# A change to a kernel

A Trainium2 kernel in raw Bass. Each change is traced through the code before it is run; then its result is given, and at the end why.

## The inputs

From the reference program:

~~~python
kernel_name = 'mk_flamingo_gated_d4_seqx_r8_f17b95'
~~~

The reference program's inputs, by name, type and shape:

~~~text
x: float32 [16, 64, 128]
ctx_1024: float32 [16, 64, 128]
mask_BxS_ff1: float32 [16, 64]
mask_BxS2_ik0: int32 [16, 64]
g_xattn: float32 [4]
g_ffn: float32 [4]
L0_ffn_gate_w: float32 [8, 128]
L0_ffn_gate_b: float32 [8]
L0_ffn_w1: float32 [8, 128, 512]
L0_ffn_b1: float32 [8, 512]
L0_ffn_w2: float32 [8, 512, 128]
L0_ffn_b2: float32 [8, 128]
L1_xattn_wq: float32 [128, 128]
L1_xattn_bq: float32 [128]
L1_xattn_wk: float32 [128, 128]
L1_xattn_bk: float32 [128]
L1_xattn_wv: float32 [128, 128]
L1_xattn_bv: float32 [128]
L1_xattn_wo: float32 [128, 128]
L1_xattn_bo: float32 [128]
L1_ffn_Wg: float32 [8, 128]
L1_ffn_W1: float32 [8, 352, 128]
L1_ffn_W2: float32 [8, 128, 352]
L1_ffn_W3: float32 [8, 352, 128]
L2_xattn_Ws: float32 [128, 128]
L2_xattn_W: float32 [128, 128]
L2_xattn_w: float32 [128, 1]
L2_xattn_b: float32 [1, 128]
L2_xattn_Wcw: float32 [1, 128]
L2_xattn_bcw: float32 [1]
L2_xattn_Wcb: float32 [1, 128]
L2_xattn_bcb: float32 [1]
L2_ffn_Wg: float32 [16, 128]
L2_ffn_W1: float32 [16, 128, 128]
L2_ffn_b1: float32 [16, 128]
L2_ffn_W2: float32 [16, 128, 128]
L2_ffn_b2: float32 [16, 128]
L2_ffn_W3: float32 [16, 128, 128]
L2_ffn_b3: float32 [16, 128]
L3_xattn_W_q: float32 [128, 128]
L3_xattn_W_k: float32 [128, 128]
L3_xattn_W_v: float32 [128, 128]
L3_xattn_W_o: float32 [128, 128]
L3_ffn_shared_up: float32 [1, 128, 512]
L3_ffn_shared_down: float32 [1, 512, 128]
L3_ffn_routed_up: float32 [8, 128, 512]
L3_ffn_routed_down: float32 [8, 512, 128]
L3_ffn_router_w: float32 [128, 8]
~~~

## The kernel

This version passes the check below. Parts that the changes do not touch are left out, as marked.

~~~python
from contextlib import ExitStack
import numpy as np
import concourse.bass as bass
from concourse import mybir
F32 = mybir.dt.float32
F32R = mybir.dt.float32r
BF16 = mybir.dt.bfloat16
I32 = mybir.dt.int32
ACT = mybir.ActivationFunctionType
ALU = mybir.AluOpType
AX = mybir.AxisListType.X
P = 128
B, S = 16, 64
T = B * S
TILES = T // P
HALF = T // 2
HT = TILES // 2
HEADS, HD = 16, 8
PAIRS = B // 2
EPS = 1e-5
DECAY = 0.9
NEG = -1e30
# ... lines 23 to 40 left out
    def run(self, eng, body):
        body(0)
        if self.loop_end > 1:
            with eng.Fori(1, self.loop_end) as it:
                body(it)
        for it in range(max(self.loop_end, 1), self.bodies):
            body(it)
MOES = [
    Moe(0, 8, 512, False, 2, 2, biases=5),
    Moe(1, 8, 352, True, 2, 2),
    Moe(2, 16, 128, True, 4, 4, biases=3),
    Moe(3, 9, 512, False, 2, 2, routed=8),
]
PACKS = {
    "p_first": {"gates": (8,), "ident": (P,), "cen": (P,)},
    "p_attn1": {"rope": (4, S), "hmask": (4,), "rmask": (4,), "abias": (7,), "attn1": (6, P), "wg0": (8,), "gb0": (8,)},
    "p_rest": {"attn3": (6, P), "wg1": (8,), "wg2": (16,), "before": (4, 4), "wg3": (8,), "l2w": (2, P), "l2pad": (63,), "l2uv": (2, 158), "l2b": (3,),
               "perm": (P,)},
    "p_bf16": {"ident16": (P,), "sel8": (8, P), "sel16": (16, P)},
}
def bcast(ap, dim, count):
    shape = list(ap.shape)
    return ap.unsqueeze(dim).broadcast_to(shape[:dim] + [count] + shape[dim:])
def flamingo(nc, a, out):
    ctx = ExitStack()
    with ctx:
        def sb(name, shape, dt=F32):
            return ctx.enter_context(nc.sbuf_tensor(name, shape, dt))
        def sem(name):
            return ctx.enter_context(nc.semaphore(name))
# ... lines 71 to 73 left out
        n_lo = sb("n_lo", [P, T], F32R)
        xc = sb("xc", [P, T])
        sq = sb("sq", [P, T])
        diag = sb("diag", [P, T])
        ctxT = sb("ctxT", [P, T])
        kT = [sb("kT1", [P, T]), sb("kT3", [P, T])]
        vblk = [sb("vblk1", [P, B, 8, 18]), sb("vblk3", [P, B, 8, 18])]
        txt = sb("txt", [P, T])
        uv = sb("uv", [P, 2, S])
        work = sb("work", [P, 12 * T])
        wslot = max(m.width * m.unroll for m in MOES)
        w_f32 = sb("w_f32", [P, wslot])
# ... lines 86 to 105 left out
        rope, hmask, rmask, perm = packed["rope"], packed["hmask"], packed["rmask"], packed["perm"]
        wqk1, wqk3, abias, l2w = packed["attn1"], packed["attn3"], packed["abias"], packed["l2w"]
        l2pad, l2uvpad, l2b = packed["l2pad"], packed["l2uv"], packed["l2b"]
        ident16, sel = packed["ident16"], {8: packed["sel8"], 16: packed["sel16"]}
        wg, gb0 = [packed[f"wg{m.layer}"] for m in MOES], packed["gb0"]
# ... lines 111 to 113 left out
        minus_half = sb("minus_half", [P, TILES])
        qmask = sb("qmask", [P, S], I32)
        mbias = sb("mbias", [P, 2, S])
        var_eps = sb("var_eps", [P, TILES])
        rstd = sb("rstd", [P, TILES])
        rt = {k: sb(f"rt_{k}", [P, TILES * 16]) for k in ("lg", "cur", "e", "top8", "above", "equal", "rank", "chosen", "w")}
        rt_m = sb("rt_m", [P, 4, 4 * TILES])
        gsp = sb("gsp", [P, TILES, 3 * 16], BF16)
        gT = sb("gT", [P, T], BF16)
        mx = sb("mx", [P, 2, HEADS])
        rsum = sb("rsum", [P, 2, HEADS])
        ao = sb("ao", [P, 2, P])
        st2 = sb("st2", [P, 6, 8])
        ps = ctx.enter_context(nc.psum_tensor("ps", [P, 8, 512], F32))
        kexp = work[:, 0:4 * T].rearrange("p (b h k) -> p b h k", b=B, h=4)
        q_rows = work[:, 4 * T:8 * T].rearrange("p (r t) -> p r t", r=4)
        s_sub = work[:, 8 * T:10 * T].rearrange("p (r c) -> p r c", r=2)
        p_exp, p_tr = y_g, g_sb
        qT, aoT = xc, sq
        SCB = (2, 0)
        DOTS = (6, 5)
        KBANK = ((6, 6), (0, 2))
        VBANK = (6, 0)
        sums = work[:, 0:6 * T].rearrange("p (r c) -> p r c", r=3)
        tanhs = work[:, 6 * T:12 * T].rearrange("p (r c) -> p r c", r=3)
        in_x, in_ctx = sem("in_x"), sem("in_ctx")
        in_pack = {name: sem(f"in_{name}") for name in (*PACKS, "mask")}
        consts = sem("consts")
        tg_ready, zeros = sem("tg_ready"), sem("zeros")
        dve_link, pool_link = sem("dve_link"), sem("pool_link")
        x_done = [sem("x_done0"), sem("x_done1")]
        ln = {k: sem(f"ln_{k}") for k in ("mean", "xc", "sq", "var", "eps", "rstd", "diag", "bc", "n", "hi", "lo")}
        pre = {k: sem(f"pre_{k}") for k in ("kv", "scan", "proj", "k", "v", "vcp", "txt", "txtcp", "uv", "uvcp", "wo")}
        at = {k: sem(f"at_{k}") for k in ("q", "qT", "q_rows_lo", "q_rows_hi", "kexp", "sc", "max", "sub", "exp", "tr", "trcp", "pv", "ao", "aot", "aocp", "proj")}
        x2 = {k: sem(f"x2_{k}") for k in ("feat", "fb", "sumA", "sumB", "tanh", "dot", "soft", "exp", "wb", "tw", "d", "bc")}
        once = {k: sem(f"rt_{k}") for k in ("logit", "cur", "e", "w", "gsp", "gtr", "gT")}
        mo = [{k: sem(f"m{m.layer}_{k}") for k in ["g_full", "gcp", "hid", "act", "hi", "h_ready", "h_used", "gate", "acc", "whu", "whd", "wlu", "wld"]
              + ["mul"] * m.gated + ["xn"] * (m.layer == 3)} for m in MOES]
        w_in = [[sem(f"w{m.layer}_in{u}") for u in range(m.unroll)] for m in MOES]
        s_out = sem("s_out")
        def route_view(name, width):
            return rt[name][:, 0:TILES * width].rearrange("p (c e) -> p c e", e=width)
        def linker(eng, s):
            count = [0]
            def link(ins):
                count[0] += 1
                ins.then_inc(s, 1)
                eng.wait_ge(s, count[0])
            return link
        def half(t):
            return slice(t * HALF, (t + 1) * HALF)
        def gate_parts(m, eng, link):
            E = m.routed
            w = route_view("w", E)
            part = [gsp[:, :, r * E:(r + 1) * E] for r in range(3)]
            eng.wait_ge(once["w"], m.layer + 1)
            link(eng.tensor_copy(part[0], w))
            link(eng.tensor_tensor(w, w, part[0], ALU.subtract))
            link(eng.tensor_copy(part[1], w))
            link(eng.tensor_tensor(w, w, part[1], ALU.subtract))
            eng.tensor_copy(part[2], w).then_inc(once["gsp"], 1)
        POOL_SUMS = [g for g in range(2 * B) if (g % 3 == 2 if g < 12 else g % 2 == 1)]
        def sum_of(g):
            b, f = g // 2, (g // 2) * S + 32 * (g % 2)
            return (sums[:, g % 3].rearrange("p (f s) -> p f s", s=S), bcast(xc[:, f:f + 32], 2, S), bcast(txt[:, b * S:(b + 1) * S], 1, 32))
        block = ctx.enter_context(nc.Block())
        @block.sync
        def _(sp):
            sp.dma_start(x[:, :], a["xT"]).then_inc(in_x, 16)
            sp.dma_start(packed["p_first"][:, :], a["p_first"]).then_inc(in_pack["p_first"], 16)
            sp.dma_start(ctxT[:, :], a["ctxT"]).then_inc(in_ctx, 16)
            sp.dma_start(packed["p_attn1"][:, :], a["p_attn1"]).then_inc(in_pack["p_attn1"], 16)
            sp.dma_start(packed["p_rest"][:, :], a["p_rest"]).then_inc(in_pack["p_rest"], 16)
            def load(m, u, e):
                dst = w_f32[:, u * m.width:(u + 1) * m.width]
                src = a[f"w{m.layer}"][bass.ds(e, 1)].rearrange("e p w -> (e p) w")
                sp.dma_start(dst, src).then_inc(w_in[m.layer][u], 16)
            for m in MOES:
                if m.layer:
                    sp.wait_ge(mo[m.layer - 1]["wld"], MOES[m.layer - 1].experts)
                for u in range(m.unroll):
                    load(m, u, u)
                if m.layer == 0:
                    sp.dma_start(packed["p_bf16"][:, :].bitcast(mybir.dt.uint16), a["p_bf16"]).then_inc(in_pack["p_bf16"], 16)
                    sp.dma_start(qmask[:, :], a["mask_rows"]).then_inc(in_pack["mask"], 16)
                def body(it):
                    for u in range(m.unroll):
                        if not isinstance(it, int) or (it + 1) * m.unroll + u < m.experts:
                            sp.wait_ge(mo[m.layer]["wld"], it * m.unroll + u + 1)
                            load(m, u, (it + 1) * m.unroll + u)
                m.run(sp, body)
            for t in range(2):
                sp.wait_ge(x_done[t], 8)
                sp.dma_start(out[:, half(t)], x[:, half(t)]).then_inc(s_out, 16)
            sp.wait_ge(s_out, 32)
        @block.tensor
        def _(pe):
            def keep_busy(count, bank):
                for _ in range(count):
                    pe.matmul(ps[:, bank], ident16, sel[8].rearrange("p e c -> p (e c)")[:, 0:HALF], start=True, stop=True)
            def norm_mean(j, t):
                if j:
                    pe.wait_ge(x_done[t], j)
                pe.matmul(ps[:, t], cen_w, x[:, half(t)], start=True, stop=True).then_inc(ln["mean"], 1)
            def norm_var(j, t):
                pe.wait_ge(ln["sq"], 2 * j + t + 1)
                for i in range(HT):
                    c = t * HT + i
                    mm = pe.matmul(ps[:, 2 + t, i:i + 1], sq[:, c * P:(c + 1) * P], var_w[:, :], start=True, stop=True)
                mm.then_inc(ln["var"], 1)
            def norm_spread(j, t):
                pe.wait_ge(ln["diag"], 2 * j + t + 1)
                pe.matmul(ps[:, 4 + t], ones_w[:, :], diag[:, half(t)], start=True, stop=True).then_inc(ln["bc"], 1)
            def logits(m, t):
                E = m.routed
                pe.wait_ge(ln["n"], 2 * (2 * m.layer + 1) + t + 1)
                for c in range(t * HT, (t + 1) * HT):
                    mm = pe.matmul(ps[:, 6, c * E:(c + 1) * E], n[:, c * P:(c + 1) * P], wg[m.layer], start=True, stop=True)
                mm.then_inc(once["logit"], 1)
            def norm(j, between=None):
# ... lines 234 to 243 left out
                for t in range(2):
                    norm_spread(j, t)
                pe.wait_ge(ln["xc"], 2 * j + 2)
            def norm_rest(j):
                keep_busy(2, 3)
                norm_mean(j, 1)
                keep_busy(3, 3)
                if j != 5:
                    norm_spread(j, 0)
                norm_var(j, 1)
                logits(MOES[j // 2], 0)
                keep_busy(4, 7)
                norm_spread(j, 1)
                pe.wait_ge(ln["xc"], 2 * j + 2)
            def prepare_keys(i, t):
                w, bank = (wqk1, wqk3)[i], KBANK[i][t]
                pe.matmul(ps[:, bank], w[:, 2], ctxT[:, half(t)], start=True, stop=True)
                pe.matmul(ps[:, bank + 1], w[:, 3], ctxT[:, half(t)], start=True, stop=True).then_inc(pre["proj"], 1)
            def prepare_values(i, q, part=None):
                w, r = (wqk1, wqk3)[i], 4 * i + q
                if q >= 2 and not part:
                    pe.wait_ge(pre["vcp"], r - 1)
                for b in range(4 * q + 2 * (part or 0), 4 * q + (2 if part == 0 else 4)):
                    for h2 in range(2):
                        mm = pe.matmul(ps[h2 * S:(h2 + 1) * S, VBANK[i] + q % 2, (b % 4) * P:(b % 4 + 1) * P],
                                       ctxT[:, b * S:(b + 1) * S], w[:, 4], start=True, stop=True)
                if part != 0:
                    mm.then_inc(pre["v"], 1)
            def prepare_text():
                for t in range(2):
                    pe.matmul(ps[:, 6 + t], l2w[:, 0], ctxT[:, half(t)], start=True, stop=True).then_inc(pre["txt"], 1)
            def prepare_weighted(r, part):
                for b in range(B // 2 * part, B // 2 * (part + 1)):
                    mm = pe.matmul(ps[:, 7, r * S:(r + 1) * S], l2uvpad[:, r, 30 - 2 * b:30 - 2 * b + P], ctxT[:, b * S:(b + 1) * S],
                                   start=(b == 0), stop=(b == B - 1))
                if part:
                    mm.then_inc(pre["uv"], 1)
            def attention(i):
                w = (wqk1, wqk3)[i]
                for t in range(2):
                    pe.wait_ge(ln["n"], 2 * (2, 6)[i] + t + 1)
                    if t == 1:
                        pe.wait_ge(ln["n"], 2 * (2, 6)[i] + 2)
                    pe.matmul(ps[:, 4 * t], w[:, 0], n[:, half(t)], start=True, stop=True)
                    pe.matmul(ps[:, 4 * t + 1], w[:, 1], n[:, half(t)], start=True, stop=True).then_inc(at["q"], 1)
                if i == 0:
                    prepare_values(0, 2)
                    prepare_values(0, 3)
                base = PAIRS * i
                def scores(p):
# ... lines 294 to 299 left out
                    for r in range(4):
                        cols = slice(256 * (r % 2), 256 * (r % 2) + 256)
                        for b in range(2):
                            c = p * P + b * S
                            mm = pe.matmul(ps[b * S:(b + 1) * S, SCB[p % 2] + r // 2, cols], q_rows[:, r, c:c + S],
                                           kexp[:, 2 * p + b], start=True, stop=True)
                    mm.then_inc(at["sc"], 1)
                def turn(p):
                    g = base + p
                    pe.wait_ge(at["exp"], g + 1)
                    if p == 0:
                        pe.wait_ge(at["qT"], 2 * i + 2)
                    for hp in range(8):
                        if hp % 4 == 0 and g:
                            pe.wait_ge(at["trcp"], 2 * g - 1 + hp // 4)
                        mm = pe.transpose(ps[:, 4 + hp // 4, (hp % 4) * P:(hp % 4 + 1) * P],
                                          p_exp[:, p % 2, hp * P:(hp + 1) * P], ident)
                        if hp % 4 == 3:
                            mm.then_inc(at["tr"], 1)
                def values(p):
                    g = base + p
                    if g:
                        pe.wait_ge(at["ao"], g)
                    for hp in range(8):
                        if hp % 4 == 0:
                            pe.wait_ge(at["trcp"], 2 * g + 1 + hp // 4)
                        for b in range(2):
                            mm = pe.matmul(ps[b * S:(b + 1) * S, 6, hp * 18:(hp + 1) * 18],
                                           p_tr[:, p % 2, hp * P + b * S:hp * P + (b + 1) * S],
                                           vblk[i][:, 2 * p + b, hp], start=True, stop=True)
                    mm.then_inc(at["pv"], 1)
                def turn_out(p):
                    g = base + p
                    pe.wait_ge(at["ao"], g + 1)
                    if g:
                        pe.wait_ge(at["aocp"], g)
                    if p == HT:
                        pe.wait_ge(x_done[0], (3, 7)[i])
                    pe.transpose(ps[:, 7, 0:P], ao[:, p % 2], ident).then_inc(at["aot"], 1)
                def project(t):
                    pe.wait_ge(at["aocp"], base + HT * (t + 1))
                    pe.wait_ge(pre["wo"], i + 1)
                    pe.matmul(ps[:, 7], w[:, 5], aoT[:, half(t)], start=True, stop=True).then_inc(at["proj"], 1)
                scores(0)
                scores(1)
                for p in range(PAIRS):
                    turn(p)
                    if p + 2 < PAIRS:
                        scores(p + 2)
                    if p == PAIRS - 1:
                        norm_mean((3, 7)[i], 0)
                    if p == HT + 2:
                        turn_out(HT)
                    values(p)
                    if p == HT + 1:
                        project(0)
                    elif p:
                        turn_out(p - 1)
                norm_var((3, 7)[i], 0)
                turn_out(PAIRS - 1)
                project(1)
            def weights_out(t, r):
                pe.wait_ge(x2["d"], 2 * t + r + 1)
                pe.matmul(ps[:, (0, 6)[t] + r], ones_w[:, :], (diag, sq)[r][:, half(t)], start=True, stop=True).then_inc(x2["bc"], 1)
            def pair_sums():
                pe.wait_ge(pre["txtcp"], 2)
                for t in range(2):
                    pe.wait_ge(ln["n"], 2 * 4 + t + 1)
                    pe.matmul(ps[:, t], l2w[:, 1], n[:, half(t)], start=True, stop=True).then_inc(x2["feat"], 1)
                for g in range(2 * B):
                    if g in (4, 5):
                        prepare_keys(1, g - 4)
                    if 8 <= g < 16:
                        if g == 8:
                            pe.wait_ge(pre["k"], 4)
                        prepare_values(1, (g - 8) // 2, g % 2)
                    if 16 <= g < 20:
                        prepare_weighted((g - 16) // 2, g % 2)
                    if g == 29:
                        pe.wait_ge(pre["vcp"], 8)
                    if g in (29, 30):
                        weights_out(0, g - 29)
                    pe.wait_ge(x2["tanh"], g + 1)
                    for q in range(4):
                        mm = pe.matmul(ps[32 * q:32 * q + 32, DOTS[g // B]], l2pad[:, 31 - g:63 - g],
                                       tanhs[:, g % 3, q * 512:(q + 1) * 512], start=(g % B == 0), stop=(g % B == B - 1))
                    mm.then_inc(x2["dot"], 1)
                norm_mean(5, 0)
                norm_var(5, 0)
                keep_busy(8, 3)
                norm_spread(5, 0)
                keep_busy(4, 3)
                for r in range(2):
                    weights_out(1, r)
            def moe(m):
                s, L = mo[m.layer], m.layer
                j, N, U, E = 2 * L + 1, m.n, m.unroll, m.routed
                def wap(w, u, lo, size, rows=P):
                    return w[0:rows, u * m.width + lo:u * m.width + lo + size]
                def products(dst, u, lo, size, rows, hi, low, first=True, last=True):
                    passes = [(w_hi, hi), (w_hi, low), (w_lo, hi)]
                    for c, (wt, mv) in enumerate(passes):
                        for i in range(len(dst)):
                            mm = pe.matmul(dst[i], wap(wt, u, lo, size, rows), mv[i],
                                           start=(first and c == 0), stop=(last and c == 2))
                    return mm
                def up(it, k):
                    u, sl, step = (k // N) % U, k % 2, it * m.steps + k
# ... lines 408 to 438 left out
                def spread(it, k):
                    e = it * U + k // N
                    if isinstance(it, int) and e == 0:
                        pe.wait_ge(once["gT"], m.layer + 1)
                    else:
                        pe.wait_ge(s["gcp"], e)
                    for t in range(2):
                        mm = pe.matmul(ps[:, 6 + t], sel[E][:, bass.ds(e, 1)].rearrange("p a c -> p (a c)"), gT[:, half(t)], start=True, stop=True)
                    mm.then_inc(s["g_full"], 1)
                if L == 0:
# ... lines 449 to 457 left out
                def turn_gates():
                    if L == 0:
                        pe.wait_ge(in_pack["p_bf16"], 16)
                    pe.wait_ge(once["gsp"], L + 1)
                    for c in range(TILES):
                        mm = pe.transpose(ps[0:3 * E, 7].bitcast(BF16)[:, c * P:(c + 1) * P], gsp[:, c, 0:3 * E], ident16)
                    mm.then_inc(once["gtr"], 1)
# ... lines 465 to 488 left out
            def second_keys():
                pe.wait_ge(pre["k"], 1)
                prepare_keys(0, 1)
# ... lines 492 to 507 left out
        def _(act):
            def norm_square(j, t):
                act.wait_ge(ln["mean"], 2 * j + t + 1)
                act.activation(sq[:, half(t)], ps[:, t], ACT.Square).then_inc(ln["sq"], 1)
            def norm_copy(j, t):
                act.copy(xc[:, half(t)], ps[:, t]).then_inc(ln["xc"], 1)
            def norm_high(j, t):
                act.wait_ge(ln["n"], 2 * j + t + 1)
                act.copy(n_hi[:, half(t)], n[:, half(t)]).then_inc(ln["hi"], 1)
            def norm(j):
                for t in range(2):
                    norm_square(j, t)
                for t in range(2):
                    norm_copy(j, t)
                if j % 2:
                    for t in range(2):
                        norm_high(j, t)
            def norm_rest(j):
                norm_square(j, 1)
                norm_copy(j, 1)
                for t in range(2):
                    norm_high(j, t)
            def split_hi(m, it, k):
# ... lines 531 to 535 left out
                o = u * m.width
                act.copy(w_hi[:, o:o + m.up], w_f32[:, o:o + m.up]).then_inc(s["whu"], 1)
                if m.biases:
                    act.copy(w_hi[:, o + m.up:o + m.split], w_f32[:, o + m.up:o + m.split])
                    if not (isinstance(it, int) and e < U):
                        act.wait_ge(s["gate"], m.gates * (e - U + 1))
                    act.copy(w_bias[:, u, 0:m.biases], w_f32[:, o + m.split:o + m.width]).then_inc(s["whd"], 1)
                else:
                    act.copy(w_hi[:, o + m.up:o + m.split], w_f32[:, o + m.up:o + m.split]).then_inc(s["whd"], 1)
            def first_weights(m):
                if m.layer:
                    act.wait_ge(mo[m.layer - 1]["h_used"], MOES[m.layer - 1].down_total)
                for u in range(m.unroll):
                    split_hi(m, 0, u)
            def prepare_text():
                for t in range(2):
                    act.wait_ge(pre["txt"], t + 1)
                    act.copy(txt[:, half(t)], ps[:, 6 + t]).then_inc(pre["txtcp"], 1)
            def attention(i):
                base = PAIRS * i
                def out_copy(p):
                    act.wait_ge(at["aot"], base + p + 1)
                    if i == 0:
                        ins = act.activation(aoT[:, p * P:(p + 1) * P], ps[:, 7, 0:P], ACT.Identity, bias=abias[:, 6:7])
                    else:
                        ins = act.copy(aoT[:, p * P:(p + 1) * P], ps[:, 7, 0:P])
                    ins.then_inc(at["aocp"], 1)
                for t in range(2):
# ... lines 564 to 567 left out
                for p in range(PAIRS):
# ... lines 569 to 571 left out
                    act.activation(p_exp[:, p % 2], s_sub[:, p % 2], ACT.Exp).then_inc(at["exp"], 1)
                    if p >= 2:
                        out_copy(p - 2)
                    for hh in range(2):
                        act.wait_ge(at["tr"], 2 * (base + p) + hh + 1)
                        if base + p >= 2:
                            act.wait_ge(at["pv"], base + p - 1)
                        act.copy(p_tr[:, p % 2, half(hh)], ps[:, 4 + hh]).then_inc(at["trcp"], 1)
                    if p == PAIRS - 1:
                        norm_square((3, 7)[i], 0)
                out_copy(PAIRS - 2)
                norm_copy((3, 7)[i], 0)
                out_copy(PAIRS - 1)
            def softmax_exp(t):
                act.wait_ge(x2["soft"], t + 1)
                act.activation(h_act[:, 0, 0:512], h_act[:, 1, 0:512], ACT.Exp).then_inc(x2["exp"], 1)
            def weights_tanh(t):
                act.wait_ge(x2["wb"], t + 1)
                for r in range(2):
                    act.activation(st2[:, 4 + r], st2[:, 2 + r], ACT.Tanh, bias=l2b[:, 1 + r:2 + r]).then_inc(x2["tw"], 1)
            def pair_sums():
                for g in range(2 * B):
                    if g == 20:
                        softmax_exp(0)
                    if g == 26:
                        weights_tanh(0)
                    of_pool = len([p for p in POOL_SUMS if p <= g])
                    if g in POOL_SUMS:
                        act.wait_ge(x2["sumB"], of_pool)
                    else:
                        act.wait_ge(x2["sumA"], g + 1 - of_pool)
                    if g >= 3:
                        act.wait_ge(x2["dot"], g - 2)
                    act.activation(tanhs[:, g % 3], sums[:, g % 3], ACT.Tanh).then_inc(x2["tanh"], 1)
                norm_square(5, 0)
                norm_copy(5, 0)
                softmax_exp(1)
                weights_tanh(1)
            def moe(m):
                s, L = mo[m.layer], m.layer
                N, U, E = m.n, m.unroll, m.routed
                if L == 2:
                    act.wait_ge(once["logit"], 2 * (m.layer + 1))
                    act.activation(route_view("e", E), ps[:, 6, 0:TILES * E].rearrange("p (c e) -> p c e", e=E), ACT.Sigmoid).then_inc(once["e"], 1)
                else:
                    act.wait_ge(once["cur"], (1, 2, 0, 3)[m.layer])
                    act.activation(route_view("e", E), route_view("cur", E), ACT.Exp).then_inc(once["e"], 1)
                def hidden(it, k):
                    step, sl = it * m.steps + k, k % 2
                    act.wait_ge(s["hid"], step + 1)
                    if m.biases and k % N == 0:
                        act.wait_ge(s["whd"], it * U + k // N + 1)
                    if not (isinstance(it, int) and step < 2):
                        act.wait_ge(s["h_ready"], step - 1)
                    if m.gated:
                        size = m.chunks[(k % N) // 2][1]
                        kw = {"bias": w_bias[:, (k // N) % U, 0:1]} if L == 2 else {}
                        act.activation(h_act[0:size, sl, 0:HALF], ps[0:size, 2 * sl], ACT.Silu, **kw).then_inc(s["act"], 1)
                    else:
                        kw = {"bias": w_bias[:, (k // N) % U, k % N:k % N + 1]} if L == 0 else {}
                        act.activation(h_act[:, sl], ps[:, 2 * sl:2 * sl + 2].rearrange("p a c -> p (a c)"), ACT.Gelu, **kw).then_inc(s["act"], 1)
                def high(it, k):
                    step, sl, size = it * m.steps + k, k % 2, m.chunks[(k % N) // 2][1]
                    act.wait_ge(s["mul"], step + 1)
                    if not (isinstance(it, int) and step < 2):
                        act.wait_ge(s["h_used"], step - 1)
                    act.copy(h_hi[0:size, sl, 0:HALF], h_act[0:size, sl, 0:HALF]).then_inc(s["hi"], 1)
                def gates(it, k):
                    e = it * U + k
                    act.wait_ge(s["g_full"], e + 1)
                    if not (isinstance(it, int) and e < 2):
                        act.wait_ge(s["gate"], m.gates * (e - 1))
                    act.copy(g_sb[:, k % 2], ps[:, 6:8].rearrange("p a c -> p (a c)")).then_inc(s["gcp"], 1)
                def copy_gates():
                    act.wait_ge(once["gtr"], L + 1)
                    act.wait_ge(zeros, 1)
                    act.copy(gT[0:3 * E, :], ps[0:3 * E, 7].bitcast(BF16)).then_inc(once["gT"], 1)
                lag = 4 if m.act_high else 3
                def after(it, k):
                    if isinstance(it, int) and it == 0 and k == N and L != 2:
                        copy_gates()
                    e = (k - 1) // N if (k - 1) % N == N - 1 else None
                    if e is not None and not (isinstance(it, int) and not 0 <= it * U + e < E):
                        gates(it, e)
                    e = (k - lag) // N if (k - lag) % N == N - 1 else None
                    if e is not None and not (isinstance(it, int) and not U <= it * U + e + U < m.experts):
                        split_hi(m, it, e + U)
                def body(it):
                    for k in range(m.steps):
                        if isinstance(it, int) and it == 0 and k == 2 and L == 2:
                            copy_gates()
                        if not isinstance(it, int) or it * m.steps + k < m.total:
                            hidden(it, k)
                            if m.act_high and not (isinstance(it, int) and it == 0 and k == 0):
                                high(it, k - 1)
                        after(it, k)
# ... lines 668 to 673 left out
            act.wait_ge(in_pack["p_first"], 16)
            act.activation(tg, tg, ACT.Tanh).then_inc(tg_ready, 1)
            act.wait_ge(in_ctx, 16)
            act.activation(diag[:, :], ctxT[:, :], ACT.Square).then_inc(pre["kv"], 1)
# ... lines 678 to 698 left out
        def _(dve):
            link = linker(dve, dve_link)
            def norm_eps(j, t):
                dve.wait_ge(ln["var"], 2 * j + t + 1)
                dve.tensor_scalar(var_eps[:, t * HT:(t + 1) * HT], ps[:, 2 + t, 0:HT], EPS, None, ALU.add).then_inc(ln["eps"], 1)
            def norm_diag(j, t):
                dve.wait_ge(ln["rstd"], 2 * j + t + 1)
                dve.tensor_tensor(diag[:, half(t)].rearrange("p (c k) -> p c k", k=P), bcast(ident, 1, HT),
                                  bcast(rstd[:, t * HT:(t + 1) * HT], 2, P), ALU.mult).then_inc(ln["diag"], 1)
            def norm_out(j, t):
                dve.wait_ge(ln["bc"], 2 * j + t + 1)
                dve.wait_ge(ln["xc"], 2 * j + t + 1)
                dve.tensor_tensor(n[:, half(t)], xc[:, half(t)], ps[:, 4 + t], ALU.mult).then_inc(ln["n"], 1)
            def norm_low(j, t):
                dve.wait_ge(ln["hi"], 2 * (j // 2) + t + 1)
                dve.tensor_tensor(n_lo[:, half(t)], n[:, half(t)], n_hi[:, half(t)].bitcast(F32), ALU.subtract).then_inc(ln["lo"], 1)
            def norm(j, between=None):
                for step in (norm_eps, norm_diag, norm_out) + (norm_low,) * (j % 2):
                    if between and step is norm_out:
                        between()
                    for t in range(2):
                        step(j, t)
            def norm_rest(j):
                if j != 5:
                    norm_diag(j, 0)
                    norm_out(j, 0)
                norm_eps(j, 1)
                norm_low(j, 0)
                norm_diag(j, 1)
                norm_out(j, 1)
                norm_low(j, 1)
            def rotate(dst, t, banks, tab, bias):
                v = dst[:, half(t)].rearrange("p (b s) -> p b s", s=S)
                tmp = y_g[:, t, 0:HALF].rearrange("p (b s) -> p b s", s=S)
                b0 = abias[:, bias:bias + 1] if bias is not None else 0.0
                b1 = abias[:, bias + 1:bias + 2] if bias is not None else 0.0
                dve.scalar_tensor_tensor(v, ps[:, banks].rearrange("p (b s) -> p b s", s=S), b0, bcast(rope[:, tab], 1, 8), ALU.add, ALU.mult)
                link(dve.scalar_tensor_tensor(tmp, ps[:, banks + 1].rearrange("p (b s) -> p b s", s=S), b1, bcast(rope[:, tab + 1], 1, 8), ALU.add, ALU.mult))
                return dve.tensor_tensor(v, v, tmp, ALU.add)
            def prepare_keys(i, t):
                dve.wait_ge(pre["proj"], 2 * i + t + 1)
                rotate(kT[i], t, KBANK[i][t], 2, 2 if i == 0 else None).then_inc(pre["k"], 1)
            def prepare_values(i, q):
                r = 4 * i + q
                dve.wait_ge(pre["v"], r + 1)
                if r == 0:
                    dve.wait_ge(zeros, 1)
                for h2 in range(2):
                    rows = slice(64 * h2, 64 * h2 + 64)
                    src = ps[rows, VBANK[i] + q % 2].rearrange("p (b h c d) -> p (b h) c d", b=4, h=8, c=2)[:, :, h2]
                    dst = vblk[i][rows, 4 * q:4 * q + 4].rearrange("p b h (c d) -> p (b h) c d", c=2)[:, :, h2, 0:8]
                    ins = dve.tensor_copy(dst, src)
                ins.then_inc(pre["vcp"], 1)
            def attention(i):
# ... lines 753 to 760 left out
                def soft(p):
                    g = base + p
                    dve.wait_ge(at["sc"], g + 1)
                    sc = ps[:, SCB[p % 2]:SCB[p % 2] + 2].rearrange("p a (h k) -> p (a h) k", k=S)
                    dve.tensor_reduce(mx[:, p % 2], sc, AX, ALU.max).then_inc(at["max"], 1)
                    dve.wait_ge(at["max"], g + 1)
                    if g >= 2:
                        dve.wait_ge(at["exp"], g - 1)
                    dve.tensor_tensor(s_sub[:, p % 2].rearrange("p (h k) -> p h k", k=S), sc, bcast(mx[:, p % 2], 2, S),
                                      ALU.subtract).then_inc(at["sub"], 1)
                def output(p):
                    g = base + p
                    dve.wait_ge(at["pv"], g + 1)
                    o = ps[:, 6, 0:144].rearrange("p (h c) -> p h c", c=9)
                    link(dve.reciprocal(rsum[:, p % 2], o[:, :, 8]))
                    if g >= 2:
                        dve.wait_ge(at["aot"], g - 1)
                    dve.tensor_tensor(ao[:, p % 2].rearrange("p (h d) -> p h d", d=HD), o[:, :, 0:HD], bcast(rsum[:, p % 2], 2, HD),
                                      ALU.mult).then_inc(at["ao"], 1)
                def update(t):
                    dve.wait_ge(at["proj"], 2 * i + t + 1)
                    bo = abias[:, 5:6] if i == 0 else 0.0
                    dve.scalar_tensor_tensor(x[:, half(t)], ps[:, 7], bo, x[:, half(t)], ALU.add, ALU.add).then_inc(x_done[t], 1)
# ... lines 784 to 799 left out
            def softmax(t):
                dve.wait_ge(x2["dot"], B * (t + 1))
                link(dve.tensor_tensor(raw, ps[:, DOTS[t]].rearrange("p (f s) -> p f s", s=S), bcast(mbias[:, 1], 1, 8), ALU.add))
                link(dve.tensor_reduce(st2[:, 0], raw, AX, ALU.max))
                dve.tensor_tensor(raw, raw, bcast(st2[:, 0], 2, S), ALU.subtract).then_inc(x2["soft"], 1)
            def share(t):
                dve.wait_ge(x2["exp"], t + 1)
                link(dve.tensor_reduce(st2[:, 0], e3, AX, ALU.add))
                link(dve.reciprocal(st2[:, 1], st2[:, 0]))
            def weigh(t, r):
                dve.wait_ge(pre["uvcp"], 1)
                link(dve.tensor_tensor(t3, e3, bcast(uv[:, r], 1, 8), ALU.mult))
                link(dve.tensor_reduce(st2[:, 2 + r], t3, AX, ALU.add))
                if r == 0:
                    return
                for r in range(2):
                    ins = dve.tensor_tensor(st2[:, 2 + r], st2[:, 2 + r], st2[:, 1], ALU.mult)
                ins.then_inc(x2["wb"], 1)
            def scale_rows(t, r):
                dve.wait_ge(x2["tw"], 2 * t + r + 1)
                rows = slice(t * P // 2, (t + 1) * P // 2)
                link(dve.tensor_scalar(st2[:, 2 + r], st2[:, 4 + r], tg[:, 2:3], None, ALU.mult))
                dve.tensor_tensor((diag, sq)[r][:, half(t)].rearrange("p (c f) -> p c f", f=8), bcast(perm[:, rows], 2, 8),
                                  bcast(st2[:, 2 + r], 1, P // 2), ALU.mult).then_inc(x2["d"], 1)
            def update(t):
                dve.wait_ge(x2["bc"], 2 * t + 1)
                link(dve.tensor_tensor(xc[:, half(t)], n[:, half(t)], ps[:, (0, 6)[t]], ALU.mult))
                dve.wait_ge(x2["bc"], 2 * t + 2)
                link(dve.tensor_tensor(xc[:, half(t)], xc[:, half(t)], ps[:, (0, 6)[t] + 1], ALU.add))
                dve.tensor_tensor(x[:, half(t)], x[:, half(t)], xc[:, half(t)], ALU.add).then_inc(x_done[t], 1)
            def pair_sums():
                for t in range(2):
                    dve.wait_ge(x2["feat"], t + 1)
                    dve.tensor_scalar(xc[:, half(t)], ps[:, t], l2b[:, 0:1], None, ALU.add).then_inc(x2["fb"], 1)
                dve.wait_ge(x2["fb"], 2)
                dve.wait_ge(pre["txtcp"], 2)
                for g in range(2 * B):
                    if g in (7, 8):
                        prepare_keys(1, g - 7)
                    if g in (11, 13, 15, 17):
                        prepare_values(1, (g - 11) // 2)
                    if g == 3:
                        dve.tensor_scalar(wqk3[:, 5], wqk3[:, 5], tg[:, 3:4], None, ALU.mult).then_inc(pre["wo"], 1)
                        dve.wait_ge(in_pack["mask"], 16)
                        link(dve.tensor_scalar(mbias[:, 0], qmask[:, :], -1.0, 1.0, ALU.mult, ALU.add))
                        link(dve.tensor_scalar(mbias[:, 1], mbias[:, 0], NEG, None, ALU.mult))
                    if g == 22:
                        dve.wait_ge(pre["uv"], 2)
                        dve.tensor_copy(uv[:, :, :], ps[:, 7, 0:2 * S].rearrange("p (r s) -> p r s", r=2)).then_inc(pre["uvcp"], 1)
                    if g == 19:
                        softmax(0)
                    if g == 22:
                        share(0)
                    if g in (23, 24):
                        weigh(0, g - 23)
                    if g in (27, 28):
                        scale_rows(0, g - 27)
                    if g == 31:
                        update(0)
                    if g in POOL_SUMS:
                        continue
                    if g >= 3:
                        dve.wait_ge(x2["tanh"], g - 2)
                    dve.tensor_tensor(*sum_of(g), ALU.add).then_inc(x2["sumA"], 1)
                softmax(1)
                norm_eps(5, 0)
                share(1)
                for r in range(2):
                    weigh(1, r)
                norm_diag(5, 0)
                for r in range(2):
                    scale_rows(1, r)
                norm_out(5, 0)
                update(1)
            def top(cur, count, width, chosen):
                top8, need = route_view("top8", 8), rt_m[:, 1, 0:TILES]
                above, equal, rank = (route_view(k, width) for k in ("above", "equal", "rank"))
                for c in range(TILES):
                    ins = dve.max(top8[:, c], cur[:, c])
                link(ins)
                least = bcast(top8[:, :, count - 1], 2, width)
                dve.tensor_tensor(equal, cur, least, ALU.is_equal)
                link(dve.tensor_tensor(above, cur, least, ALU.is_gt))
                dve.tensor_reduce(need, above, AX, ALU.add)
                link(dve.tensor_tensor_scan(rt["rank"][:, 0:TILES * width], starts[width][:, :], rt["equal"][:, 0:TILES * width], 0.0, ALU.mult, ALU.add))
                link(dve.tensor_tensor(rank, rank, bcast(need, 2, width), ALU.add))
                link(dve.scalar_tensor_tensor(equal, rank, float(count), equal, ALU.is_le, ALU.mult))
                link(dve.tensor_tensor(chosen, above, equal, ALU.add))
            def route(m):
                s, L, E = mo[m.layer], m.layer, m.routed
                e, cur, w, chosen = (route_view(k, E) for k in ("e", "cur", "w", "chosen"))
                if L == 2:
# ... lines 892 to 897 left out
                    higher, same = (route_view(k, 16).rearrange("p c (g k) -> p c g k", g=4) for k in ("above", "equal"))
                    mine, others = bcast(best, 3, 4), bcast(best, 2, 4)
                    dve.tensor_tensor(higher, others, mine, ALU.is_gt)
                    link(dve.tensor_tensor(same, others, mine, ALU.is_equal))
                    link(dve.tensor_tensor(same, same, bcast(packed["before"], 1, TILES), ALU.mult))
                    link(dve.tensor_tensor(same, same, higher, ALU.add))
                    link(dve.tensor_reduce(rank, same, AX, ALU.add))
                    link(dve.tensor_scalar(rank, rank, 1.5, -4.0, ALU.is_gt, ALU.mult))
                    link(dve.tensor_tensor(cur4, e4, bcast(rank, 3, 4), ALU.add))
                    top(cur, 4, 16, chosen)
                else:
                    top(cur, m.topk, E, chosen)
            def weigh_chosen(m):
                s, L, E = mo[m.layer], m.layer, m.routed
                e, w, chosen = (route_view(k, E) for k in ("e", "w", "chosen"))
                dve.wait_ge(once["e"], m.layer + 1)
                total, inv = rt_m[:, 0, 0:TILES], rt_m[:, 1, 0:TILES]
                link(dve.tensor_tensor(w, e, chosen, ALU.mult))
                link(dve.tensor_reduce(total, e if L == 3 else w, AX, ALU.add))
                link(dve.reciprocal(inv, total))
                link(dve.tensor_scalar(inv, inv, tg[:, 4 + L:5 + L], 2.5 if L == 2 else 1.0, ALU.mult, ALU.mult))
                dve.tensor_tensor(w, w, bcast(inv, 2, E), ALU.mult).then_inc(once["w"], 1)
            def moe(m):
                s, L = mo[m.layer], m.layer
                N, U, E = m.n, m.unroll, m.routed
# ... lines 923 to 942 left out
                if L == 0:
                    dve.wait_ge(once["logit"], 2 * (m.layer + 1))
                    link(dve.tensor_tensor(route_view("lg", E), lg, bcast(gb0, 1, TILES), ALU.add))
                    lg = route_view("lg", E)
                if L != 2:
                    dve.wait_ge(once["logit"], 2 * (m.layer + 1))
                    link(dve.tensor_reduce(rt_m[:, 3, 0:TILES], lg, AX, ALU.max))
                    dve.tensor_tensor(cur, lg, bcast(rt_m[:, 3, 0:TILES], 2, E), ALU.subtract).then_inc(once["cur"], 1)
                if L == 2:
                    route(m)
# ... lines 953 to 1044 left out
        def _(pool):
            link = linker(pool, pool_link)
            def norm(j):
                for t in range(2):
                    r = slice(t * HT, (t + 1) * HT)
                    pool.wait_ge(ln["eps"], 2 * j + t + 1)
                    pool.tensor_tensor(rstd[:, r], var_eps[:, r], minus_half[:, r], ALU.pow).then_inc(ln["rstd"], 1)
            def split_lo(m, it, k):
                s, U = mo[m.layer], m.unroll
                u, e = k % U, it * U + k
                o = u * m.width
                for hi, lo, c0, c1 in (("whu", "wlu", 0, m.up), ("whd", "wld", m.up, m.split)):
                    pool.wait_ge(s[hi], e + 1)
                    pool.tensor_tensor(w_lo[:, o + c0:o + c1], w_f32[:, o + c0:o + c1], w_hi[:, o + c0:o + c1].bitcast(F32),
                                       ALU.subtract).then_inc(s[lo], 1)
            def first_weights(m):
                for u in range(m.unroll):
                    split_lo(m, 0, u)
            def expand_keys(i, q):
                src = kT[i][:, 4 * q * S:4 * (q + 1) * S].rearrange("p (b k) -> p b k", b=4)
                pool.tensor_tensor(kexp[:, 4 * q:4 * q + 4], bcast(src, 2, 4), bcast(bcast(hmask, 2, S), 1, 4), ALU.mult).then_inc(at["kexp"], 1)
            def pair_sums():
                pool.wait_ge(x2["fb"], 2)
                pool.wait_ge(pre["txtcp"], 2)
                for g in POOL_SUMS:
                    if g >= 3:
                        pool.wait_ge(x2["tanh"], g - 2)
                    pool.tensor_tensor(*sum_of(g), ALU.add).then_inc(x2["sumB"], 1)
            def moe(m, then=None):
                s, U = mo[m.layer], m.unroll
                if m.layer != 2:
                    gate_parts(m, pool, link)
                if then:
                    then()
                if m.layer == 3:
                    pool.wait_ge(s["xn"], 1)
                def accumulate(it, k):
                    e = it * U + k
                    pool.wait_ge(s["gate"], m.gates * (e + 1))
                    if not (isinstance(it, int) and e == 0):
                        pool.wait_ge(s["acc"], e)
                    pool.tensor_tensor(x[:, :], x[:, :], y_g[:, k % 2], ALU.add).then_inc(s["acc"], 1)
                def body(it):
                    for k in range(U):
                        if isinstance(it, int) and it * U + k >= m.experts - 1:
                            break
                        accumulate(it, k)
                        if not isinstance(it, int) or it * U + k + U < m.experts:
                            split_lo(m, it, k + U)
                m.run(pool, body)
            for i in range(2):
                link(pool.memset(vblk[i][:].rearrange("p b h c -> p (b h c)"), 0.0))
                for h2 in range(2):
                    ones = vblk[i][64 * h2:64 * h2 + 64].rearrange("p b h (c d) -> p (b h) c d", c=2)[:, :, h2, 8:9]
                    link(pool.memset(ones, 1.0))
            pool.memset(gT[:, :], 0.0).then_inc(zeros, 1)
            pool.wait_ge(consts, 1)
            norm(0)
            first_weights(MOES[0])
            norm(1)
            pool.wait_ge(in_pack["p_attn1"], 16)
            pool.wait_ge(pre["k"], 2)
            for q in range(2):
                expand_keys(0, q)
# ... lines 1109 to 1116 left out
            norm(5)
            pool.wait_ge(pre["k"], 4)
            for q in range(2):
                expand_keys(1, q)
# ... lines 1121 to 1125 left out
def constants():
# ... lines 1127 to 1144 left out
    c["before"] = np.tile(np.tril(np.ones((4, 4), np.float32), -1).reshape(1, 16), (P, 1))
# ... lines 1146 to 1150 left out
    c["perm"] = perm
    return c
def kernel(**inputs):
    import concourse.bacc as bacc
# ... lines 1155 to 1157 left out
    def rows(v):
        return np.tile(v.reshape(1, -1), (P, 1))
    def chunked(w):
        e, h, d = w.shape
        c = -(-h // P)
        w = np.concatenate([w, np.zeros((e, c * P - h, d), w.dtype)], axis=1)
        return w.reshape(e, c, P, d).transpose(0, 2, 1, 3).reshape(e, P, c * d)
    def tr(w):
        return w.transpose(0, 2, 1)
    def col(v):
        return v.reshape(v.shape[0], -1, P).transpose(0, 2, 1)
    swap = np.arange(P) ^ 1
    def attention_weights(wq, wk, wv, wo):
        return np.stack([wq.T, wq[swap].T, wk.T, wk[swap].T, wv.T, wo.T], axis=1)
# ... lines 1172 to 1197 left out
    arr["mask_rows"] = f(np.tile(np.repeat(i["mask_BxS2_ik0"], 2, axis=0), (4, 1)))
    nc = bacc.Bacc("TRN2", target_bir_lowering=False, num_devices=1)
    aps = {k: nc.dram_tensor(f"in_{k}", v.shape, mybir.dt.from_np(v.dtype), kind="ExternalInput").ap() for k, v in arr.items()}
    out = nc.dram_tensor("out_xT", (P, T), F32, kind="ExternalOutput").ap()
# ... lines 1202 to 1205 left out
~~~

## The check

Each version is built for the chip and then run in the instruction-level simulator with its race detector on. The run must end, and the outputs must be finite and agree with the reference within bounds. A version can fail by a data race, a semaphore race, a deadlock, NaN or inf, wrong values, a read of memory that it has not written, or a refusal by the build. The simulator fills memory that was never written with NaN and refuses most reads of bytes that still belong to an earlier tile.

## Change 1, to the kernel above

~~~diff
--- before.py
+++ after.py
@@ -132,10 +132,10 @@
         qT, aoT = xc, sq
         SCB = (2, 0)
         DOTS = (6, 5)
-        KBANK = ((6, 6), (0, 2))
+        KBANK = ((6, 6), (0, 4))
+        FEAT = (2, 3)
         VBANK = (6, 0)
-        sums = work[:, 0:6 * T].rearrange("p (r c) -> p r c", r=3)
-        tanhs = work[:, 6 * T:12 * T].rearrange("p (r c) -> p r c", r=3)
+        pairs = work[:, 0:12 * T].rearrange("p (r c) -> p r c", r=6)
         in_x, in_ctx = sem("in_x"), sem("in_ctx")
         in_pack = {name: sem(f"in_{name}") for name in (*PACKS, "mask")}
         consts = sem("consts")
@@ -173,9 +173,9 @@
             link(eng.tensor_tensor(w, w, part[1], ALU.subtract))
             eng.tensor_copy(part[2], w).then_inc(once["gsp"], 1)
         POOL_SUMS = [g for g in range(2 * B) if (g % 3 == 2 if g < 12 else g % 2 == 1)]
-        def sum_of(g):
-            b, f = g // 2, (g // 2) * S + 32 * (g % 2)
-            return (sums[:, g % 3].rearrange("p (f s) -> p f s", s=S), bcast(xc[:, f:f + 32], 2, S), bcast(txt[:, b * S:(b + 1) * S], 1, 32))
+        def sum_of(g, features):
+            b, f = g // 2, (g // 2) % (B // 2) * S + 32 * (g % 2)
+            return (pairs[:, g % 6].rearrange("p (f s) -> p f s", s=S), bcast(features[:, f:f + 32], 2, S), bcast(txt[:, b * S:(b + 1) * S], 1, 32))
         block = ctx.enter_context(nc.Block())
         @block.sync
         def _(sp):
@@ -365,7 +365,7 @@
                 pe.wait_ge(pre["txtcp"], 2)
                 for t in range(2):
                     pe.wait_ge(ln["n"], 2 * 4 + t + 1)
-                    pe.matmul(ps[:, t], l2w[:, 1], n[:, half(t)], start=True, stop=True).then_inc(x2["feat"], 1)
+                    pe.matmul(ps[:, FEAT[t]], l2w[:, 1], n[:, half(t)], start=True, stop=True).then_inc(x2["feat"], 1)
                 for g in range(2 * B):
                     if g in (4, 5):
                         prepare_keys(1, g - 4)
@@ -382,7 +382,7 @@
                     pe.wait_ge(x2["tanh"], g + 1)
                     for q in range(4):
                         mm = pe.matmul(ps[32 * q:32 * q + 32, DOTS[g // B]], l2pad[:, 31 - g:63 - g],
-                                       tanhs[:, g % 3, q * 512:(q + 1) * 512], start=(g % B == 0), stop=(g % B == B - 1))
+                                       pairs[:, g % 6, q * 512:(q + 1) * 512], start=(g % B == 0), stop=(g % B == B - 1))
                     mm.then_inc(x2["dot"], 1)
                 norm_mean(5, 0)
                 norm_var(5, 0)
@@ -590,6 +590,9 @@
                 for r in range(2):
                     act.activation(st2[:, 4 + r], st2[:, 2 + r], ACT.Tanh, bias=l2b[:, 1 + r:2 + r]).then_inc(x2["tw"], 1)
             def pair_sums():
+                for t in range(2):
+                    act.wait_ge(x2["feat"], t + 1)
+                    act.copy(xc[:, half(t)], ps[:, FEAT[t]]).then_inc(x2["fb"], 1)
                 for g in range(2 * B):
                     if g == 20:
                         softmax_exp(0)
@@ -600,9 +603,7 @@
                         act.wait_ge(x2["sumB"], of_pool)
                     else:
                         act.wait_ge(x2["sumA"], g + 1 - of_pool)
-                    if g >= 3:
-                        act.wait_ge(x2["dot"], g - 2)
-                    act.activation(tanhs[:, g % 3], sums[:, g % 3], ACT.Tanh).then_inc(x2["tanh"], 1)
+                    act.activation(pairs[:, g % 6], pairs[:, g % 6], ACT.Tanh, bias=l2b[:, 0:1]).then_inc(x2["tanh"], 1)
                 norm_square(5, 0)
                 norm_copy(5, 0)
                 softmax_exp(1)
@@ -828,10 +829,7 @@
                 link(dve.tensor_tensor(xc[:, half(t)], xc[:, half(t)], ps[:, (0, 6)[t] + 1], ALU.add))
                 dve.tensor_tensor(x[:, half(t)], x[:, half(t)], xc[:, half(t)], ALU.add).then_inc(x_done[t], 1)
             def pair_sums():
-                for t in range(2):
-                    dve.wait_ge(x2["feat"], t + 1)
-                    dve.tensor_scalar(xc[:, half(t)], ps[:, t], l2b[:, 0:1], None, ALU.add).then_inc(x2["fb"], 1)
-                dve.wait_ge(x2["fb"], 2)
+                dve.wait_ge(x2["feat"], 2)
                 dve.wait_ge(pre["txtcp"], 2)
                 for g in range(2 * B):
                     if g in (7, 8):
@@ -858,9 +856,9 @@
                         update(0)
                     if g in POOL_SUMS:
                         continue
-                    if g >= 3:
-                        dve.wait_ge(x2["tanh"], g - 2)
-                    dve.tensor_tensor(*sum_of(g), ALU.add).then_inc(x2["sumA"], 1)
+                    if g >= 6:
+                        dve.wait_ge(x2["dot"], g - 5)
+                    dve.tensor_tensor(*sum_of(g, ps[:, FEAT[g // B]]), ALU.add).then_inc(x2["sumA"], 1)
                 softmax(1)
                 norm_eps(5, 0)
                 share(1)
@@ -1067,9 +1065,9 @@
                 pool.wait_ge(x2["fb"], 2)
                 pool.wait_ge(pre["txtcp"], 2)
                 for g in POOL_SUMS:
-                    if g >= 3:
-                        pool.wait_ge(x2["tanh"], g - 2)
-                    pool.tensor_tensor(*sum_of(g), ALU.add).then_inc(x2["sumB"], 1)
+                    if g >= 6:
+                        pool.wait_ge(x2["dot"], g - 5)
+                    pool.tensor_tensor(*sum_of(g, xc[:, half(g // B)]), ALU.add).then_inc(x2["sumB"], 1)
             def moe(m, then=None):
                 s, U = mo[m.layer], m.unroll
                 if m.layer != 2:
~~~

### Trace

1. The diff, in order.
   - `KBANK` for the second layer goes from (0, 2) to (0, 4), so `prepare_keys(1, 1)` uses banks 4 and 5.
   - `FEAT = (2, 3)` is new. The feature matmuls move from banks 0, 1 to 2, 3.
   - `sums` and `tanhs` (three slots each) become `pairs`, six slots of 2T = 2048 columns in the same `work`.
   - `sum_of(g, features)` takes its feature source as an argument and, in the feature column f only, reduces b modulo 8.
   - PE: the dot matmuls read `pairs[:, g % 6]`.
   - ACT: two new copies from `FEAT` to `xc` increment `fb`. Tanh runs in place with bias `l2b[:, 0:1]`, and its wait on `dot` is gone.
   - DVE: the two biased evacuations and the wait on `fb` go. It waits `feat` 2, reads PSUM directly, and waits `dot` g-5 from g = 6.
   - Pool: reads `xc[:, half(g // B)]` with the same `dot` wait.

2. Key banks. PE writes banks 4 and 5 at g = 5. Their last readers are `norm_out(4, t)` reading `ps[:, 4 + t]`. PE has already waited `ln["n"]` 9 and 10 before the feature matmuls, so both reads are over. `DOTS[1]` = 5 is first written at g = 16. DVE reads the keys at g = 8, and PE waits `pre["k"]` 4 at its own g = 8. Banks 0 and 1 at g = 4 follow `pe.wait_ge(ln["xc"], 2 * j + 2)`. Values then reuse banks 0 and 1 only after that `pre["k"]` wait.

3. Feature banks. Bank 2 was read by `norm_eps(4, 0)` and bank 3 by `norm_eps(4, 1)`. Both reads precede `ln["n"]`: eps, Pool's rstd, diag, bc and n form a semaphore chain for t = 0. For t = 1, the feature matmul waits n = 10, whose chain contains eps 10. The next writers are `norm_var(5, 0)` on bank 2 and `keep_busy(8, 3)` on bank 3. Both come after PE waited `tanh` 32, which follows every sum. `prepare_weighted` uses bank 7 and `weights_out(0, r)` uses banks 0 and 1. No PE write meets a feature read.

4. Do ACT and DVE meet in bank 2? ACT: `act.wait_ge(x2["feat"], t + 1)`, then a copy of bank 2. DVE: `dve.wait_ge(x2["feat"], 2)`, then pair 0 reads bank 2. The old `fb` wait, which DVE had used for its own result, is gone, so no semaphore orders ACT's copy of bank 2 before DVE's read. Both only read, so no value can be stale in the ordinary sense. The Trainium skill's PSUM page does count two engines reading one bank and quadrant at once as a collision.
   By time: `feat` 1 follows `norm_out(4, 0)`, and `feat` 2 follows `norm_out(4, 1)`. That second op takes about (120 + 512) / 0.96 = 658 ns when it runs straight after the first. By the Trainium skill's ScalarE page a 512-column copy with immediate scale and bias takes about 186 + 0.833 × 512 = 612 ns. The copy starts at `feat` 1, so it should end just before DVE starts. ACT's next copy is on bank 3, while DVE's pair 0 stays in bank 2. DVE does not reach bank 3 before g = 16. An actual overlap is therefore unlikely but is not excluded by a semaphore. It stays open as a risk: it fails only if the detector treats unordered reads of one bank as a conflict.

5. The `xc` writes by ACT. The prior reader is `norm_out(4, t)`, which precedes `feat` t+1 through PE's wait on n. Pool waits `fb` 2 before its first read. Later, `update(0)` at DVE g = 31 writes `xc` half 0. Its wait `bc` 1 comes from PE g = 29, after `tanh` 29, so Pool's reads for g < 16 are done. `update(1)` follows `bc` 3, after all tanh. `norm_copy(5, 0)` is queued after the last tanh and waits mean.

6. Indices. For g = 31: b = 15, f = 7·64 + 32 = 480, ending at 512 in bank 3. For g = 16: b = 8, f = 0 in half 1. The old f was 512, the same column. Slots: 31 % 6 = 1, and the highest slot 5 ends at 12T.

7. Slot reuse. Pair g = 6 writes slot 0 after `dot` 1, which is pair 0's matmuls. A middle trip, g = 17 (Pool), waits `dot` 12, so pair 11 in slot 5 has been consumed. The last, g = 31, waits 26, covering pair 25 in slot 1. Each dot follows its tanh, so both ACT accesses are also finished. ACT needs no `dot` wait because it writes only the slot whose sum it waited for. `sumA` has only DVE increments and `sumB` only Pool increments.

8. Ends of `work`. Its earlier users include attention 0's `kexp`, `q_rows` and `s_sub`, which are separated from here by a whole MoE layer and its norm. Afterwards `expand_keys(1, q)` writes 0:4T, now slots 0 and 1, read by PE for pairs 30 and 31. Pool has passed `norm(5)`, waiting eps 11. DVE's `norm_eps(5, 0)` sits behind `softmax(1)` with `dot` 32 and the later `var` 11. Matmuls complete in order by the Trainium skill's TensorE page, so that read is closed. Some aliases are in left-out lines of the kernel.

9. Deadlock.
   - PE g = 8 waits keys 4. DVE reaches g = 8 after pair 7, which needed `dot` 2.
   - DVE g = 11 needs `v` 5 from PE g = 9, which needs tanh 9 and so pairs up to 8, all issued.
   - DVE g = 15 needs `v` 7 from PE g = 13, hence pairs up to 12, done.
   - DVE g = 19 needs `dot` 16. ACT g = 20 needs `soft` 1 from DVE g = 19.
   - DVE g = 22 needs `uv` 2 from PE g = 19, with pairs up to 18.
   - DVE g = 27 needs `tw` from ACT g = 26, hence pairs up to 25.
   - DVE g = 31 needs `bc` 2 from PE g = 30, hence pairs up to 29, and 29 is Pool's.
   
   No cycle.

10. Arithmetic and legality. tanh(feature + text + bias) equals the old form, since the bias is per partition in both. DVE's sum has one PSUM input, one SBUF input and an SBUF output. Pool reads only SBUF. ACT's first use of `l2b` comes after DVE's wait on `feat`. That follows PE's use of `l2w` from the same `p_rest` transfer, so the bytes are loaded.

11. Weighing. Slots, banks against PE writes, indices and counts close. The riskiest access is DVE's pair 0 read of bank 2 beside ACT's copy of it. The printed order gives only `feat` 2, and timing suggests that the copy has just ended. Both are reads of settled data, so a pass is the likelier forecast, with a bank conflict as the main alternative.

Verdict before the run: it passes the check (chance of passing: 63 in 100).

### Result

The version failed with a data race.

~~~text
PsumBankConflict: PSUM bank conflict (core 0): DVE READ(ps) and the earlier Activation READ(ps) both use PSUM bank 2, partitions 0-31, and nothing orders them: the earlier instruction is Activation instruction #217 and engine DVE is only synchronized with Activation instructions through #204.
Prior Instruction I-3945 : ACT TensorCopy wait:S[x2_feat]>=1 out=[dt.float32@xc_set:[[1024, 128], [1, 512]]] in=[dt.float32@ps_set+1024:[[4096, 128], [1, 512]]]  update:S[x2_fb]++1
Current Instruction I-5458 : DVE TensorTensor wait:S[pre_txtcp]>=2 out=[dt.float32@work_set:[[12288, 128], [1, 2048]]] in=[dt.float32@ps_set+1024:[[4096, 128], [1, 32], [0, 64]], dt.float32@txt_set:[[1024, 128], [0, 32], [1, 64]]] op=AluOpType.add  update:S[x2_sumA]++1
~~~

## Trying a fix

Step 4 named it: I-3945 is ACT's copy of `ps[:, FEAT[0]]`, I-5458 is DVE's pair 0 sum, both in bank 2. DVE has synchronized through Activation #204, short of #217. Waiting `fb` 2 covers both copies, bank 3 included.

~~~diff
--- before.py
+++ after.py
@@ -830,5 +830,5 @@
                 dve.tensor_tensor(x[:, half(t)], x[:, half(t)], xc[:, half(t)], ALU.add).then_inc(x_done[t], 1)
             def pair_sums():
-                dve.wait_ge(x2["feat"], 2)
+                dve.wait_ge(x2["fb"], 2)
                 dve.wait_ge(pre["txtcp"], 2)
                 for g in range(2 * B):
~~~

ACT's two copies wait for `feat` 1 and 2, so `fb` 2 orders both feature matmuls and both copies before every DVE sum. The copies wait on no sum, so the wait adds no cycle, and no count changes. Later writes to banks 2 and 3 follow `tanh` 32. The remaining risk is a second conflict hidden behind the first, mainly in the left-out aliases of `work`; the printed slot and bank orders close. Chance of passing: 88 in 100.

The patched version passed the check.

The pass confirms that ordering DVE's sums after ACT's copies removes the conflict; the patched version was not run on a chip. The patch cures the fault and keeps the direct PSUM reads. It gives up overlap of pair 0 with ACT's bank 3 copy: by the code, `fb` 1 would order bank 2, and the `dot` waits before g = 16 already order bank 3.

## Why change 1 failed

The deciding rule is the one behind the message, on the PSUM page that step 4 cites: two engines on one bank and quadrant need ordering, reads against reads included. Before the change, DVE alone evacuated the feature banks, and the sums read `xc` in SBUF.

On a chip, overlap raises `PSUM_COLLISION` and mostly gives colliding readers wrong data. Whether this pair overlaps depends on timing that no semaphore controls.

The trace in hindsight. The verdict went wrong at step 4. It found the exact pair and wrote that "no semaphore orders ACT's copy of bank 2 before DVE's read", then discounted it: "no value can be stale in the ordinary sense". A collision spoils reads of settled contents too, so they are no defence. The 658 ns against 612 ns estimate is no ordering. It also assumes that ACT starts the copy the moment `feat` reaches 1. Step 11 repeated the error with "Both are reads of settled data". The deleted `fb` wait and the two different readers of `FEAT[0]` were enough to decide the case.

Bank 3 was already ordered in the failing version: before g = 16 DVE has waited `dot` up to 9, and each `dot` follows a `tanh` queued after both copies on FIFO ACT. The patched version's `fb` 2 therefore adds order for bank 3 that was already there.

Step 9 skipped PE's `vcp` waits. They close: `vcp` 5 and 6 come from DVE at g = 11 and 13, and PE needs them at g = 12 and 14. `vcp` 8 comes from DVE at g = 17, and PE needs it at g = 29.

To carry over. When a change lets a second engine read or write a PSUM bank in a quadrant that another engine accesses, look for a semaphore path from one access's completion to the other's start. A shared producer semaphore does not order two readers, and estimated durations do not either.
